# A change to a kernel

A Trainium2 kernel in raw Bass for eight cores. Each change is traced through the code before it is run; then its result is given, and at the end why.

## The inputs

From the reference program:

~~~python
kernel_name = 'mk_seq_postln_d1_jaxref_2048_7a1d29'
def setup_inputs(seed: int = 0):
    np.random.seed(seed)
    _w = jnp.asarray
    def _L0_attn_setup():
        import jax, jax.numpy as jnp
        import numpy as np
        B, T, D = (4, 2048, 2048)
        HS, NH, NG = (128, 16, 4)
        R = NH // NG
        key = jax.random.key(seed)
        ks = jax.random.split(key, 8)
        s = 0.02
        return {'x': jax.random.normal(ks[0], (B, T, D), dtype=jnp.float32), 'WQ': jax.random.normal(ks[1], (HS * NH, D), dtype=jnp.float32) * s, 'bQ': jax.random.normal(ks[2], (HS * NH,), dtype=jnp.float32) * s, 'WK': jax.random.normal(ks[3], (HS * NG, D), dtype=jnp.float32) * s, 'bK': jax.random.normal(ks[4], (HS * NG,), dtype=jnp.float32) * s, 'WV': jax.random.normal(ks[5], (HS * NG, D), dtype=jnp.float32) * s, 'bV': jax.random.normal(ks[6], (HS * NG,), dtype=jnp.float32) * s, 'proj': jax.random.normal(ks[7], (HS * NH, D), dtype=jnp.float32) * s}
    _L0_attn_in = _L0_attn_setup()
    def _L0_ffn_setup():
        import jax, jax.numpy as jnp
        import numpy as np
        B, S, H, I = (1, 64, 2048, 6144)
        def _quantized_matmul(x, w, scale):
            wq = w.astype(jnp.float8_e4m3fn).astype(x.dtype)
            y = jnp.einsum('bsi,io->bso', x, wq)
            return y * scale
        key = jax.random.key(seed)
        ks = jax.random.split(key, 7)
        return {'x': jax.random.normal(ks[0], (B, S, H), dtype=jnp.float32), 'gate_w': jax.random.normal(ks[1], (H, I), dtype=jnp.float32) * 0.02, 'up_w': jax.random.normal(ks[2], (H, I), dtype=jnp.float32) * 0.02, 'down_w': jax.random.normal(ks[3], (I, H), dtype=jnp.float32) * 0.02, 'gate_scale': jax.random.uniform(ks[4], (I,), dtype=jnp.float32, minval=0.5, maxval=1.5), 'up_scale': jax.random.uniform(ks[5], (I,), dtype=jnp.float32, minval=0.5, maxval=1.5), 'down_scale': jax.random.uniform(ks[6], (H,), dtype=jnp.float32, minval=0.5, maxval=1.5)}
    _L0_ffn_in = _L0_ffn_setup()
    _d = {
        "L0_attn_x": _L0_attn_in["x"],
        "L0_attn_WQ": _L0_attn_in["WQ"],
        "L0_attn_bQ": _L0_attn_in["bQ"],
        "L0_attn_WK": _L0_attn_in["WK"],
        "L0_attn_bK": _L0_attn_in["bK"],
        "L0_attn_WV": _L0_attn_in["WV"],
        "L0_attn_bV": _L0_attn_in["bV"],
        "L0_attn_proj": _L0_attn_in["proj"],
        "L0_ffn_gate_w": _L0_ffn_in["gate_w"],
        "L0_ffn_up_w": _L0_ffn_in["up_w"],
        "L0_ffn_down_w": _L0_ffn_in["down_w"],
        "L0_ffn_gate_scale": _L0_ffn_in["gate_scale"],
        "L0_ffn_up_scale": _L0_ffn_in["up_scale"],
        "L0_ffn_down_scale": _L0_ffn_in["down_scale"],
    }
    _x0 = _d["L0_attn_x"]
    _d["L0_attn_x"] = jax.random.normal(jax.random.fold_in(jax.random.key(seed), 1), (4, 2048, 2048), dtype=_x0.dtype)
    del _x0
    return _d
~~~

## The kernel

This version passes the check below. Parts that the changes do not touch are left out, as marked.

~~~python
import contextlib
import numpy as np
import ml_dtypes
import concourse.bass as bass
import concourse.mybir as mybir
from concourse.bass_utils import run_bass_kernel_spmd
from concourse.alu_op_type import AluOpType
AF = mybir.ActivationFunctionType
AX = mybir.AxisListType
F32 = mybir.dt.float32
BF16 = mybir.dt.bfloat16
I32 = mybir.dt.int32
ADD, SUB, MUL, MAXOP = AluOpType.add, AluOpType.subtract, AluOpType.mult, AluOpType.max
BAND, BOR = AluOpType.bitwise_and, AluOpType.bitwise_or
INV_SQRT_HS = 0.08838834764831845
B, T, D, I = 4, 2048, 2048, 6144
DC, IC, NQ, NTOK = D // 128, I // 128, 8, 1024
NCORES = 2 * B
CHUNKS = [[0, 3, 4, 7, 8, 11, 12, 15], [1, 2, 5, 6, 9, 10, 13, 14]]
EXT = [256 * (q + 1) for q in range(NQ)]
EXPBITS, HALFBIT = 0x7F800000, 0x00400000
SHIFT = float(2 ** 20)
MAGIC_MIN = 1.5 * 2.0 ** 14
PIECES = [(k, i, p) for i in range(2) for k in "gu" for p in range(2)]
NP_EARLY = len(PIECES)
STEP_P = []
# ... lines 27 to 33 left out
NPC = len(PIECES)
assert NPC == 288
ND_AT = [sum(1 for x in PIECES[:j + 1] if x[0] == "d") for j in range(NPC)]
PIECE = {x: j for j, x in enumerate(PIECES)}
NF0 = 42
SPILL = {x: j for j, x in enumerate((i, h) for i in range(IC) for h in range(2) if h or i >= NF0)}
NX = 96
KV_FIRST = {0: 0, 1: 16, 2: 64, 3: 80}
Q_FIRST = {0: 32, 1: 48}
SQN, XFN, WRN = 6, 4, 4
def phase_of(n):
    for sc, f in KV_FIRST.items():
        if f <= n < f + DC:
            return ("kv", sc, n - f)
    for h, f in Q_FIRST.items():
        if f <= n < f + DC:
            return ("q", h, n - f)
PHASES = [(0, "kv", 0, 0), (16, "kv", 1, 8), (32, "q", 0, 16), (48, "q", 1, 20), (64, "kv", 2, 24), (80, "kv", 3, 32)]
EVICT_AFTER = {f + DC - 1 + 5: (f, kind, k, e0) for f, kind, k, e0 in PHASES if f + DC - 1 + 5 < NX}
EVICT_END = PHASES[-1]
WQ_AT = {12 + (5 * w) // 4: w for w in range(DC)}
RND_A1 = {66: 1, 67: 1, 70: 1, 71: 1, 74: 1, 75: 1, 78: 1, 79: 1}
assert sum(RND_A1.values()) == NP_EARLY
NG = [(EXT[q] + 511) // 512 for q in range(NQ)]
GW = [[min(512, EXT[q] - 512 * g) for g in range(NG[q])] for q in range(NQ)]
G0 = [sum(NG[:q]) for q in range(NQ + 1)]
SCOL = [0, 512, 1024] + [0] * (NQ - 3)
PROJ_AT = [0, 0, 2, 3, 3, 4, 4, 0]
SCORE_AT = [3, None, 4, 5, 6, 7, None, None]
TURNS = [(k, q, g) for q in range(NQ) for k, g in [("p", g) for g in range(NG[q])] + [("z", -1)]]
TURNS = [(k, q - 1 if k == "z" else q, g) for k, q, g in TURNS if k == "p" or q] + [("z", NQ - 1, -1)]
TURN = {x: j for j, x in enumerate(TURNS)}
def build_program():
    nc = bass.Bass("TRN2", target_bir_lowering=False)
    dram = lambda n, s, d, k="ExternalInput": nc.dram_tensor(n, s, d, kind=k).ap()
    x_seq_t = dram("x_seq_t", [D, T], F32)
# ... lines 70 to 72 left out
    wkt = dram("wkt", [D, 512], F32)
    wvt = dram("wvt", [D, 512], F32)
# ... lines 75 to 87 left out
    sc_d = dram("sc_d", [48, 128, 2048], BF16, k="Internal")
# ... lines 89 to 91 left out
    BASE = 16512
    def at(n, kb, s, d):
        return nc.alloc_sbuf_tensor_at(n, s, d, offset=BASE + int(kb * 1024))
    def sem(n):
        return es.enter_context(nc.semaphore(n))
    BVI = at("BVI", 0, [128, 512], F32)
    QW = [at(f"QW{p}", 2 + 4 * p, [128, 1024], F32) for p in range(4)]
    QM = [at(f"QM{p}", 18 + 4 * p, [128, 1024], F32) for p in range(2)]
    WG = [at(f"WG{p}", 26 + 8 * p, [128, 2048], BF16) for p in range(2)]
    WU = [at(f"WU{p}", 30 + 8 * p, [128, 2048], BF16) for p in range(2)]
    KH = [at(f"KH{s}", 42 + 16 * s, [128, 2048], BF16) for s in range(4)]
    KL = [at(f"KL{s}", 46 + 16 * s, [128, 2048], BF16) for s in range(4)]
    VH = [at(f"VH{s}", 50 + 16 * s, [128, 2048], BF16) for s in range(4)]
    VL = [at(f"VL{s}", 54 + 16 * s, [128, 2048], BF16) for s in range(4)]
    WKR = [at(f"WKR{i}", 58 + 4 * i, [128, 512], F32) for i in range(WRN)]
    WVR = [at(f"WVR{i}", 60 + 4 * i, [128, 512], F32) for i in range(WRN)]
    WQH = at("WQH", 74, [128, DC * 512], BF16)
    WQL = at("WQL", 90, [128, DC * 512], BF16)
    WQX = [at("WQXa", 106, [128, 2048], F32), at("WQXb", 2, [128, 2048], F32)]
    WQT = at("WQT", 114, [128, 1024], F32)
    WQR = [at(f"WQR{i}", 118 + 2 * i, [128, 512], F32) for i in range(2)]
    QZ = at("QZ", 106, [128, 8 * 2 * 4 * 128], BF16)
    WKH = at("WKH", 122, [128, DC * 512], BF16)
    WKL = at("WKL", 138, [128, DC * 512], BF16)
    WVH = at("WVH", 154, [128, DC * 512], BF16)
    WVL = at("WVL", 170, [128, DC * 512], BF16)
    SQH = [at(f"SQH{i}", 186 + 2 * i, [128, 512], BF16) for i in range(SQN)]
    SQL = [at(f"SQL{i}", 187 + 2 * i, [128, 512], BF16) for i in range(SQN)]
    XF = [at(f"XF{i}", 198 + 2 * i, [128, 512], F32) for i in range(XFN)]
    PSH = at("PSH", 122, [128, 4 * D], BF16)
    PSL = at("PSL", 138, [128, 4 * D], BF16)
# ... lines 123 to 126 left out
    ZH = at("ZH", 180, [128, 512], BF16)
    ZL = at("ZL", 181, [128, 512], BF16)
    PT = [at(f"PT{i}", 182 + 2 * i, [128, 1024], BF16) for i in range(3)]
    MSK = [at(f"MSK{i}", 188 + i, [128, 512], BF16) for i in range(2)]
    ACC = at("ACC", 190, [128, D], F32)
    PRJ = [at(f"PRJ{i}", (2, 10, 18, 198)[i], [128, D], F32) for i in range(4)]
    R = [at(f"R{i}", 154 + 8 * i, [128, D], F32) for i in range(2)]
    XNH = [at(f"XNH{i}", 170 + 8 * i, [128, D], BF16) for i in range(2)]
    XNL = [at(f"XNL{i}", 174 + 8 * i, [128, D], BF16) for i in range(2)]
    XO = [at(f"XO{i}", 190 + 8 * i, [128, D], F32) for i in range(2)]
    XT = [at(f"XT{i}", 42 + 32 * i, [128, 4, 2, DC, 128], BF16) for i in range(2)]
    GS = [at(f"GS{i}", 190 + 2 * i, [128, 512], F32) for i in range(2)]
    FF = [at(f"FF{i}", 194 + 2 * i, [128, 512], F32) for i in range(2)]
    FO = [at(f"FO{i}", 198 + 2 * i, [128, 1024], BF16) for i in range(2)]
    DO = [at(f"DO{i}", 202 + 2 * i, [128, 1024], BF16) for i in range(2)]
    F0 = [at(f"F0_{i}", 106 + 2 * i, [128, 1024], BF16) for i in range(NF0)]
    WD = [at(f"WD{i}", 2 + 4 * i, [128, 2048], BF16) for i in range(6)]
    DSC = at("DSC", 26, [128, D], F32)
    Y = [at(f"Y{i}", 42 + 8 * i, [128, D], F32) for i in range(4)]
    F0T = at("F0T", 106 + 2 * NF0, [128, 1024 * (IC - NF0)], BF16)
    F1 = [at(f"F1_{g}", (74 if g < 4 else 106) + 8 * g, [128, 4096], BF16) for g in range(12)]
    TD = [at(f"TD{i}", 202 + 2 * i, [128, 512], F32) for i in range(2)]
    small = [BASE + 206 * 1024]
    def sm(n, cols, d=F32):
        t = nc.alloc_sbuf_tensor_at(n, [128, cols], d, offset=small[0])
        small[0] += -(-cols * (2 if d == BF16 else 4) // 32) * 32
        assert small[0] <= 229344
        return t
    IDB = sm("IDB", 128, BF16)
    GSC, USC = sm("GSC", IC), sm("USC", IC)
    BQR, BQ8, BQS, BK = sm("BQR", 16), sm("BQ8", 8), sm("BQS", 4), sm("BK", 4)
    NEGM = [sm(f"NEGM{i}", 1) for i in range(2)]
    RS = [sm(f"RS{i}", 4) for i in range(2)]
    RSUM = sm("RSUM", 1)
    RR = [sm(f"RR{i}", 1) for i in range(2)]
    STATS = sm("STATS", 96)
    MV, VE, SD, R0, T1, RSTD, NMR = [sm(n, 8) for n in ("MV", "VE", "SD", "R0", "T1", "RSTD", "NMR")]
    with contextlib.ExitStack() as st:
        PSA = st.enter_context(nc.psum_tensor("PSA", [128, 2048], F32))
        PSB = st.enter_context(nc.psum_tensor("PSB", [128, 2048], F32))
    with contextlib.ExitStack() as st:
        st.enter_context(nc.psum_tensor("PSA_again", [128, 2048], F32))
        TB = [st.enter_context(nc.psum_tensor(f"TB{i}", [128, 1024], BF16)) for i in range(4)]
    bank = [PSA[:, 512 * i:512 * (i + 1)] for i in range(4)] + [PSB[:, 512 * i:512 * (i + 1)] for i in range(4)]
    s_const, s_bqs, s_bvi, s_msk = sem("const_in"), sem("bq_summed"), sem("bv_scaled"), sem("mask_in")
    s_qw = [sem(f"ffn_raw_in{p}") for p in range(4)]
    s_qv, s_qd = sem("ffn_shifted"), sem("ffn_rounded")
    s_st = [sem(f"down_rounded_out{p}") for p in range(2)]
    s_xf = [sem(f"x_in{p}") for p in range(XFN)]
    s_xh, s_xl, s_xd = sem("x_hi"), sem("x_lo"), sem("x_used")
    s_wr = [sem(f"wkv_in{p}") for p in range(WRN)]
    s_wh, s_wl = sem("wkv_hi"), sem("wkv_lo")
    s_wq = [sem(f"wq_in{p}") for p in range(2)]
    s_wqa, s_wqr, s_wqh, s_wql = sem("wq_halved"), sem("wq_reduced"), sem("wq_hi"), sem("wq_lo")
    s_bk7, s_eh, s_el = sem("bank_summed"), sem("bank_hi"), sem("bank_lo")
    s_s, s_mx, s_ex, s_rr = sem("scores"), sem("max_ready"), sem("exp_done"), sem("rowsum_ready")
    s_ph, s_t, s_ev, s_pv = sem("p_split"), sem("pz_transposed"), sem("pzt_copied"), sem("pv_matmul")
    s_z, s_zh, s_zl = sem("z_scaled"), sem("z_hi"), sem("z_lo")
    s_pj = [sem(f"proj_in{p}") for p in range(4)]
    s_pa, s_psh, s_psl = sem("proj_added"), sem("proj_hi"), sem("proj_lo")
    s_xo = [sem(f"xo_in{p}") for p in range(2)]
    s_pm, s_ra, s_var, s_sd, s_rstd = sem("out_matmul"), sem("out_added"), sem("var_ready"), sem("std_ready"), sem("rstd_ready")
    s_nh, s_n1, s_nl = sem("xn_hi"), sem("xn_done"), sem("xn_lo")
    s_xt, s_xte = sem("xn_transposed"), sem("xt_copied")
    s_x1o = [sem(f"x1_out{p}") for p in range(2)]
    s_fo = [sem(f"f_out{p}") for p in range(2)]
    s_f0 = sem("f0_in")
    s_f1 = [sem(f"f1_in{p}") for p in range(12)]
    s_gm, s_um, s_gs, s_f, s_fh, s_fl = sem("gate_matmul"), sem("up_matmul"), sem("silu_done"), sem("f_done"), sem("f_hi"), sem("f_lo")
    s_wd = [sem(f"down_in{p}") for p in range(6)]
    s_dt, s_dm, s_de = sem("down_tile_used"), sem("down_matmul"), sem("down_read")
    s_yl, s_ds = sem("y_base_in"), sem("dsc_in")
    s_v2, s_sd2, s_r2, s_yn, s_yo = sem("var2_ready"), sem("std2_ready"), sem("rstd2_ready"), sem("y_done"), sem("y_out")
    proj_add = [3 * (j // 4) + max(j % 4 - 1, 0) for j in range(16)]
    proj_items = [(gg, k) for gg in range(4) for k in range(4)]
    def bank_done(e, f, kind, k, b):
        nb = 8 if kind == "kv" else 4
        if b == nb - 1:
            e.wait_ge(s_xd, f + DC)
        else:
            before = sum((7 if p[1] == "kv" else 3) for p in PHASES if p[0] < f)
            e.wait_ge(s_bk7, before + b + 1)
    def qz(q, hl, gg):
        o = ((q * 2 + hl) * 4 + gg) * 128
        return QZ[:, o:o + 128]
    def q_half(h, hl, oc):
        v = QZ[:].rearrange("p (q l g c) -> p q l g c", q=8, l=2, g=4)
        return v[:, 4 * h:4 * h + 4, hl, oc, :]
    def sy(e):
        for n in range(NX):
            kind, k, d = phase_of(n)
            if n < DC:
                if n >= WRN:
                    e.wait_ge(s_wl, n - WRN + 1)
                e.dma_start(out=WKR[n % WRN][:], in_=wkt[n * 128:(n + 1) * 128, :]).then_inc(s_wr[n % WRN], 16)
                e.dma_start(out=WVR[n % WRN][:], in_=wvt[n * 128:(n + 1) * 128, :]).then_inc(s_wr[n % WRN], 16)
            if n >= XFN:
                e.wait_ge(s_xl, n - XFN + 1)
            src = x_seq_t if kind == "kv" else x_own_t
            e.dma_start(out=XF[n % XFN][:], in_=src[d * 128:(d + 1) * 128, k * 512:(k + 1) * 512]
                        ).then_inc(s_xf[n % XFN], 16)
        e.wait_ge(s_xd, NX - 4)
        for i in range(2):
            e.dma_start(out=MSK[i][:], in_=masks[i]).then_inc(s_msk, 16)
        e.wait_ge(s_pa, 12)
        e.dma_start(out=XO[1][:], in_=x_own[1]).then_inc(s_xo[1], 16)
        e.wait_ge(s_psl, 4)
        e.dma_start(out=XO[0][:], in_=x_own[0]).then_inc(s_xo[0], 16)
        for t in range(NQ):
            if t + 2 < NQ:
                e.wait_ge(s_ra, 4 * (t + 1))
                e.dma_start(out=XO[t % 2][:], in_=x_own[t + 2]).then_inc(s_xo[t % 2], 16)
            e.wait_ge(s_n1, t + 1)
            e.dma_start(out=sc_x1[t], in_=R[t % 2][:]).then_inc(s_x1o[t % 2], 16)
        for (i, h), m in SPILL.items():
            e.wait_ge(s_fl, 2 * i + h + 1)
            e.dma_start(out=sc_f[h, i], in_=FO[m % 2][:]).then_inc(s_fo[m % 2], 16)
            if i == 46 and h == 1:
                e.wait_ge(s_qd, NPC)
                e.wait_ge(s_st[0], 16 * 48)
                e.wait_ge(s_st[1], 16 * 48)
                for dk in range(6):
                    e.dma_start(out=WD[dk][:], in_=sc_d[dk]).then_inc(s_wd[dk], 16)
                e.wait_ge(s_um, 2 * 47)
                e.dma_start(out=DSC[:], in_=dscb).then_inc(s_ds, 16)
        for m in range(2):
            e.wait_ge(s_fo[m], 16 * (len(SPILL) // 2))
        e.dma_start(out=F0T[:].rearrange("p (i c) -> p i c", c=1024),
                    in_=sc_f[0, NF0:IC].rearrange("i p c -> p i c")).then_inc(s_f0, 16)
        for dk in range(6, 96):
            h, c, g = dk // 48, dk // 12 % 4, dk % 12
            e.wait_ge(s_dt, dk - 5)
            e.dma_start(out=WD[dk % 6][:], in_=sc_d[dk % 48]).then_inc(s_wd[dk % 6], 16)
            if c == 0 and g == 6:
                if h:
                    e.wait_ge(s_yo, 64)
                for t in range(4):
                    e.dma_start(out=Y[t][:], in_=sc_x1[4 * h + t]).then_inc(s_yl, 16)
            if dk in (14, 18, 22, 26):
                f1_load(e, (dk - 14) // 4)
            if 36 + 4 + 6 <= dk < 54:
                f1_load(e, dk - 42)
            if dk == 53:
                y_out(e, 0)
        y_out(e, 1)
        e.wait_ge(s_yo, 128)
    def f1_load(e, g):
        e.dma_start(out=F1[g][:].rearrange("p (i c) -> p i c", c=1024),
                    in_=sc_f[1, 4 * g:4 * g + 4].rearrange("i p c -> p i c")).then_inc(s_f1[g], 16)
    def y_out(e, h):
        for t in range(4):
            e.wait_ge(s_yn, 4 * h + t + 1)
            e.dma_start(out=y[4 * h + t], in_=Y[t][:]).then_inc(s_yo, 16)
    def gp(e):
        for w in range(DC):
            if w < 2:
                e.wait_ge(s_xl, 9 + w)
            else:
                e.wait_ge(s_wqa, w - 1)
            e.dma_start(out=WQX[w % 2][:], in_=wqt[w * 128:(w + 1) * 128, :]).then_inc(s_wq[w % 2], 16)
        def load(j):
            k, i, p = PIECES[j]
            src = {"g": wgate, "u": wup, "d": wdown}[k]
            e.dma_start(out=QW[j % 4][:], in_=src[i][:, p * 1024:(p + 1) * 1024]).then_inc(s_qw[j % 4], 16)
        e.wait_ge(s_wqa, DC)
        for j in range(4):
            load(j)
        for j in range(NP_EARLY):
            e.wait_ge(s_qd, j + 1)
            if j + 4 < NP_EARLY:
                load(j + 4)
        for j in range(16):
            gg, r = j // 4, j % 4
            if j == 3:
                e.wait_ge(s_xl, NX)
            if j >= 4:
                e.wait_ge(s_pa, proj_add[j - 4] + 1)
            e.dma_start(out=PRJ[j % 4][:], in_=proj[(gg + 4 * r) * 128:(gg + 4 * r + 1) * 128, :]
                        ).then_inc(s_pj[j % 4], 16)
        e.wait_ge(s_pa, 12)
        for j in range(NP_EARLY, NP_EARLY + 4):
            load(j)
        for j in range(NP_EARLY, NPC):
            k, i, p = PIECES[j]
            e.wait_ge(s_qd, j + 1)
            if k == "d":
                m = ND_AT[j] - 1
                e.dma_start(out=sc_d[i][:, p * 1024:(p + 1) * 1024], in_=DO[m % 2][:]).then_inc(s_st[m % 2], 16)
            if j + 4 < NPC:
                load(j + 4)
    def ac(e):
        nv = [0]
        def shift(n, last):
            for j in range(nv[0], min(nv[0] + n, last)):
                e.wait_ge(s_qw[j % 4], 16 * (j // 4 + 1))
                if j >= 2:
                    e.wait_ge(s_qd, j - 1)
                e.activation(QM[j % 2][:], QW[j % 4][:], AF.Copy, bias=0.0, scale=SHIFT).then_inc(s_qv, 1)
            nv[0] = min(nv[0] + n, last)
        for dst, src in ((IDB, eyeb), (BQR, bq), (BK, bk), (GSC, gsc), (USC, usc), (BVI, bvb)):
            e.dma_start(out=dst[:], in_=src).then_inc(s_const, 16)
        def evict_hi(f, kind, k, e0):
            if kind == "kv":
                for b in range(8):
                    bank_done(e, f, kind, k, b)
                    if b < 4:
                        e.activation(KH[k][:, b * 512:(b + 1) * 512], bank[b], AF.Identity,
                                     bias=BK[:, b:b + 1], scale=1.0).then_inc(s_eh, 1)
                    else:
                        e.activation(VH[k][:, (b - 4) * 512:(b - 3) * 512], bank[b], AF.Copy).then_inc(s_eh, 1)
            else:
                if k == 0:
                    e.wait_ge(s_bqs, 1)
                for oc in range(4):
                    bank_done(e, f, kind, k, oc)
                    e.activation(q_half(k, 0, oc), bank[4 * k + oc].rearrange("p (a b) -> p a b", b=128),
                                 AF.Identity, bias=BQS[:, oc:oc + 1], scale=1.0).then_inc(s_eh, 1)
        for n in range(NX):
            if n < DC:
                e.wait_ge(s_wr[n % WRN], 32 * (n // WRN + 1))
                e.activation(WKH[:, n * 512:(n + 1) * 512], WKR[n % WRN][:], AF.Copy)
                e.activation(WVH[:, n * 512:(n + 1) * 512], WVR[n % WRN][:], AF.Copy).then_inc(s_wh, 1)
            e.wait_ge(s_xf[n % XFN], 16 * (n // XFN + 1))
            if n >= SQN:
                e.wait_ge(s_xd, n - SQN + 1)
            e.activation(SQH[n % SQN][:], XF[n % XFN][:], AF.Copy).then_inc(s_xh, 1)
            if n - 1 in WQ_AT:
                w = WQ_AT[n - 1]
                e.wait_ge(s_wqr, w + 1)
                e.activation(WQH[:, w * 512:(w + 1) * 512], WQR[w % 2][:], AF.Copy).then_inc(s_wqh, 1)
            if n in EVICT_AFTER:
                e.wait_ge(s_const, 96)
                evict_hi(*EVICT_AFTER[n])
# ... lines 360 to 364 left out
        def expo(q):
            e.wait_ge(s_mx, q + 1)
            if q >= 2:
                e.wait_ge(s_ph, G0[q - 1])
                e.wait_ge(s_rr, q - 1)
            for g in range(NG[q]):
                w = GW[q][g]
                o = SCOL[q] + g * 512
                e.activation(P32[q % 2][:, g * 512:g * 512 + w], PSA[:, o:o + w], AF.Exp, bias=NEGM[q % 2][:],
                             scale=1.0, accum_out=RS[q % 2][:, g:g + 1]).then_inc(s_ex, 1)
        def pt_copy(q, g):
            n, j, w = G0[q] + g, TURN["p", q, g], GW[q][g]
            e.wait_ge(s_t, j + 1)
            if n >= 3:
                e.wait_ge(s_pv, n - 2)
            e.activation(PT[n % 3][:, 0:2 * w], TB[j % 2][:, 0:2 * w], AF.Copy).then_inc(s_ev, 1)
        def zt_copy(q):
            j = TURN["z", q, -1]
            e.wait_ge(s_t, j + 1)
            e.activation(QZ[:, q * 1024:(q + 1) * 1024], TB[j % 2][:], AF.Copy).then_inc(s_ev, 1)
        for q in range(3):
            expo(q)
        for q in range(NQ):
# ... lines 388 to 394 left out
            for gg, k in proj_items[sum(PROJ_AT[:q]):sum(PROJ_AT[:q + 1])]:
                if k == 2:
                    e.wait_ge(s_pa, 3 * gg + 3)
                    e.activation(PSH[:, gg * D:(gg + 1) * D], ACC[:], AF.Copy).then_inc(s_psh, 1)
            if q:
                zt_copy(q - 1)
            e.wait_ge(s_z, q + 1)
            e.activation(ZH[:], Z32[:], AF.Copy).then_inc(s_zh, 1)
        zt_copy(7)
        def xt_copy(t, k):
            e.wait_ge(s_xt, 4 * t + k + 1)
            dst = XT[t // 4][:, t % 4, k // 2, 8 * (k % 2):8 * (k % 2) + 8, :]
            e.activation(dst, TB[k][:].rearrange("p (a b) -> p a b", b=128), AF.Copy).then_inc(s_xte, 1)
        def norm(t):
            rs, nm = RSTD[:, t % 2:t % 2 + 1], NMR[:, t % 2:t % 2 + 1]
            e.wait_ge(s_rstd, t + 1)
            if t >= 2:
                e.wait_ge(s_xt, 4 * (t - 1))
            e.activation(XNH[t % 2][:], R[t % 2][:], AF.Identity, bias=nm, scale=rs).then_inc(s_nh, 1)
            e.activation(R[t % 2][:], R[t % 2][:], AF.Identity, bias=nm, scale=rs).then_inc(s_n1, 1)
        for t in range(NQ):
            if t:
                xt_copy(t - 1, 0)
                xt_copy(t - 1, 1)
            e.wait_ge(s_var, t + 1)
            e.activation(SD[:, t % 2:t % 2 + 1], VE[:, t % 2:t % 2 + 1], AF.Sqrt).then_inc(s_sd, 1)
            if t:
                xt_copy(t - 1, 2)
                xt_copy(t - 1, 3)
            norm(t)
        def silu(k):
            i, h = k // 2, k % 2
            e.wait_ge(s_gm, k + 1)
            if k >= 2:
                e.wait_ge(s_f, k - 1)
            e.activation(GS[h][:], bank[4 * (i % 2) + h], AF.Silu, scale=GSC[:, i:i + 1]).then_inc(s_gs, 1)
        def f_hi(k):
            i, h = k // 2, k % 2
            e.wait_ge(s_f, k + 1)
            m = SPILL.get((i, h))
            if m is not None and m >= 2:
                e.wait_ge(s_fo[m % 2], 16 * (m // 2))
            if k == 48:
                e.wait_ge(s_x1o[0], 64)
                e.wait_ge(s_x1o[1], 64)
            e.activation(f_slot(i, h)[:, 0:512], FF[h][:], AF.Copy).then_inc(s_fh, 1)
        e.wait_ge(s_pa, 12)
        shift(1, NPC)
        for k in range(4):
            xt_copy(7, k)
        for i in range(IC + 1):
            if i:
                silu(2 * i - 2)
                silu(2 * i - 1)
                shift(1, NPC if i == IC else min(STEP_P[i] + 1, NPC))
                f_hi(2 * i - 2)
                f_hi(2 * i - 1)
            if i < IC:
                shift(STEP_P[i] + 1 - nv[0], NPC)
        for h in range(2):
            for t in range(4):
                n = 4 * h + t
                e.wait_ge(s_v2, n + 1)
                e.activation(SD[:, 4 + t:5 + t], VE[:, 4 + t:5 + t], AF.Sqrt).then_inc(s_sd2, 1)
                e.wait_ge(s_r2, n + 1)
                e.activation(Y[t][:], Y[t][:], AF.Identity, bias=NMR[:, 4 + t:5 + t], scale=RSTD[:, 4 + t:5 + t]
                             ).then_inc(s_yn, 1)
    def f_slot(i, h):
        m = SPILL.get((i, h))
        return F0[i] if m is None else FO[m % 2]
    def dv(e):
        nr = [0]
        def rnd(n):
            for j in range(nr[0], nr[0] + n):
# ... lines 469 to 477 left out
                else:
                    out = (WG if k == "g" else WU)[i % 2][:, p * 1024:(p + 1) * 1024]
                    if i >= 2:
                        e.wait_ge(s_gm if k == "g" else s_um, 2 * (i - 1))
                e.tensor_scalar(mi, mi, EXPBITS, HALFBIT, BAND, BOR)
                e.drain()
                e.scalar_tensor_tensor(w[:], m[:], MAGIC_MIN, w[:], MAXOP, SUB)
                e.drain()
                e.scalar_tensor_tensor(out, m[:], MAGIC_MIN, w[:], MAXOP, SUB).then_inc(s_qd, 1)
            nr[0] += n
        def evict_lo(f, kind, k, e0):
            if kind == "kv":
                for b in range(8):
                    e.wait_ge(s_eh, e0 + b + 1)
                    if b < 4:
                        e.scalar_tensor_tensor(KL[k][:, b * 512:(b + 1) * 512], bank[b], BK[:, b:b + 1],
                                               KH[k][:, b * 512:(b + 1) * 512], ADD, SUB).then_inc(s_el, 1)
                    else:
                        o = (b - 4) * 512
                        e.tensor_tensor(VL[k][:, o:o + 512], bank[b], VH[k][:, o:o + 512], SUB).then_inc(s_el, 1)
            else:
                for oc in range(4):
                    e.wait_ge(s_eh, e0 + oc + 1)
                    e.scalar_tensor_tensor(q_half(k, 1, oc), bank[4 * k + oc].rearrange("p (a b) -> p a b", b=128),
                                           BQS[:, oc:oc + 1], q_half(k, 0, oc), ADD, SUB).then_inc(s_el, 1)
        def wq_lo(w):
            e.wait_ge(s_wqh, w + 1)
            e.tensor_tensor(WQL[:, w * 512:(w + 1) * 512], WQR[w % 2][:], WQH[:, w * 512:(w + 1) * 512], SUB
                            ).then_inc(s_wql, 1)
        for n in range(NX):
            if n < DC:
                sl = slice(n * 512, (n + 1) * 512)
                e.wait_ge(s_wh, n + 1)
                e.tensor_tensor(WKL[:, sl], WKR[n % WRN][:], WKH[:, sl], SUB)
                e.tensor_tensor(WVL[:, sl], WVR[n % WRN][:], WVH[:, sl], SUB).then_inc(s_wl, 1)
            e.wait_ge(s_xh, n + 1)
            e.tensor_tensor(SQL[n % SQN][:], XF[n % XFN][:], SQH[n % SQN][:], SUB).then_inc(s_xl, 1)
            if n - 2 in WQ_AT:
                wq_lo(WQ_AT[n - 2])
# ... lines 517 to 539 left out
        def rowmax(q):
            e.wait_ge(s_s, q + 1)
            if q >= 2:
                e.wait_ge(s_ex, G0[q - 1])
            e.tensor_reduce(NEGM[q % 2][:], PSA[:, SCOL[q]:SCOL[q] + EXT[q]], AX.X, MAXOP, negate=True
                            ).then_inc(s_mx, 1)
        def p_split(q):
            for g in range(NG[q]):
# ... lines 548 to 552 left out
                e.drain()
                e.tensor_tensor(PLl[:, sl], P32[q % 2][:, sl], PHh[:, sl], SUB).then_inc(s_ph, 1)
            e.tensor_reduce(RSUM[:], RS[q % 2][:, 0:NG[q]], AX.X, ADD)
            e.drain()
# ... lines 557 to 560 left out
        def proj_step(gg, k):
# ... lines 562 to 570 left out
            else:
                e.wait_ge(s_psh, gg + 1)
                sl = slice(gg * D, (gg + 1) * D)
                e.tensor_tensor(PSL[:, sl], ACC[:], PSH[:, sl], SUB).then_inc(s_psl, 1)
            e.drain()
        rowmax(0)
# ... lines 577 to 579 left out
        for q in range(NQ):
# ... lines 581 to 594 left out
            e.wait_ge(s_zh, q + 1)
            e.tensor_tensor(ZL[:], Z32[:], ZH[:], SUB).then_inc(s_zl, 1)
        def newton(c, done):
            cc = slice(c, c + 1)
# ... lines 599 to 607 left out
            e.drain()
            e.scalar_tensor_tensor(NMR[:, cc], MV[:, 0:1], -1.0, RSTD[:, cc], MUL, MUL).then_inc(done, 1)
        def xn_lo(t):
            e.wait_ge(s_n1, t + 1)
            if t >= 2:
                e.wait_ge(s_xt, 4 * (t - 1))
            e.tensor_tensor(XNL[t % 2][:], R[t % 2][:], XNH[t % 2][:], SUB).then_inc(s_nl, 1)
        for t in range(NQ):
            e.wait_ge(s_xo[t % 2], 16 * (t // 2 + 1))
            if t >= 2:
                e.wait_ge(s_x1o[t % 2], 16 * (t // 2))
            for c in range(4):
                sl = slice(c * 512, (c + 1) * 512)
                e.wait_ge(s_pm, 4 * t + c + 1)
                e.tensor_tensor(R[t % 2][:, sl], bank[c], XO[t % 2][:, sl], ADD).then_inc(s_ra, 1)
                e.drain()
                e.bn_stats(STATS[:, 6 * c:6 * c + 6], R[t % 2][:, sl])
# ... lines 625 to 632 left out
        for i in range(IC + 1):
            if i:
# ... lines 635 to 644 left out
                for k in (2 * i - 2, 2 * i - 1):
                    h = k % 2
                    f = f_slot(i - 1, h)
                    e.wait_ge(s_fh, k + 1)
                    e.tensor_tensor(f[:, 512:1024], FF[h][:], f[:, 0:512], SUB).then_inc(s_fl, 1)
            if i < IC:
                rnd(STEP_P[i] - nr[0])
        for h in range(2):
            if h == 0:
                e.wait_ge(s_ds, 16)
                for m in range(2):
                    e.wait_ge(s_st[m], 16 * 48)
            e.wait_ge(s_yl, 64 * (h + 1))
            for c in range(4):
                sl = slice(c * 512, (c + 1) * 512)
                for t in range(4):
                    if t == 3:
                        e.wait_ge(s_dt, h * 48 + c * 12 + 12)
                    else:
                        e.wait_ge(s_dm, 3 * (4 * h + c) + t + 1)
                    e.tensor_tensor(TD[t % 2][:], bank[d_bank(c) + t], DSC[:, sl], MUL).then_inc(s_de, 1)
                    e.drain()
                    e.tensor_tensor(Y[t][:, sl], Y[t][:, sl], TD[t % 2][:], ADD)
                    e.drain()
                    e.bn_stats(STATS[:, 24 * t + 6 * c:24 * t + 6 * c + 6], Y[t][:, sl])
                    if c == 3:
                        e.drain()
                        e.bn_aggr(MV[:, 0:2], STATS[:, 24 * t:24 * t + 24])
                        e.drain()
                        e.tensor_single_scalar(VE[:, 4 + t:5 + t], MV[:, 1:2], 1e-5, ADD).then_inc(s_v2, 1)
                        e.wait_ge(s_sd2, 4 * h + t + 1)
                        e.drain()
                        newton(4 + t, s_r2)
    def d_bank(c):
        return 4 * (c % 2)
    def z_bank(q):
        return PSB[:, 1024 + 512 * (q % 2):1536 + 512 * (q % 2)]
    def pe(e):
        for n in range(NX):
            kind, k, d = phase_of(n)
            f, _, _, e0 = [p for p in PHASES if p[0] <= n][-1]
            if n < DC:
                e.wait_ge(s_wl, n + 1)
            if kind == "q":
                e.wait_ge(s_wql, d + 1)
            e.wait_ge(s_xl, n + 1)
            xh, xl = SQH[n % SQN], SQL[n % SQN]
            st, sp = d == 0, d == DC - 1
            if kind == "kv":
                for oc in range(4):
                    if st and k:
                        e.wait_ge(s_el, {1: 0, 2: 16, 3: 24}[k] + oc + 1)
                    sl = slice(d * 512 + oc * 128, d * 512 + (oc + 1) * 128)
                    e.matmul(bank[oc], WKH[:, sl], xh[:], start=st, stop=False)
                    e.matmul(bank[oc], WKH[:, sl], xl[:], start=False, stop=False)
                    mm = e.matmul(bank[oc], WKL[:, sl], xh[:], start=False, stop=sp)
                    if sp:
                        mm.then_inc(s_bk7, 1)
                wh, wl = WVH[:, d * 512:(d + 1) * 512], WVL[:, d * 512:(d + 1) * 512]
                for ss in range(4):
                    if st and k:
                        e.wait_ge(s_el, {1: 4, 2: 20, 3: 28}[k] + ss + 1)
                    sl = slice(ss * 128, (ss + 1) * 128)
                    e.matmul(bank[4 + ss], xh[:, sl], wh, start=st, stop=False)
                    e.matmul(bank[4 + ss], xh[:, sl], wl, start=False, stop=False)
                    mm = e.matmul(bank[4 + ss], xl[:, sl], wh, start=False, stop=sp)
                    if ss == 3:
                        mm.then_inc(s_xd, 1)
                    elif sp:
                        mm.then_inc(s_bk7, 1)
            else:
                for oc in range(4):
# ... lines 717 to 723 left out
                    if oc == 3:
                        mm.then_inc(s_xd, 1)
                    elif sp:
                        mm.then_inc(s_bk7, 1)
        def scores(q):
            if q == 0:
# ... lines 730 to 732 left out
            if q >= 3:
                e.wait_ge(s_ex, G0[2] if q == 3 else G0[q])
            for g in range(NG[q]):
                w, o = GW[q][g], SCOL[q] + 512 * g
# ... lines 737 to 745 left out
                if last:
                    e.matmul(out, IDB[:], MSK[q % 2][:, 0:w], start=False, stop=True).then_inc(s_s, 1)
        def turn_free(j):
            if j >= 2:
                e.wait_ge(s_ev, j - 1)
        def p_transpose(q, g):
            n, j, w = G0[q] + g, TURN["p", q, g], GW[q][g]
            e.wait_ge(s_ph, n + 1)
            if n == 0:
                e.wait_ge(s_el, 40)
            turn_free(j)
            tb = TB[j % 2]
            for k, src in enumerate((PHh, PLl)):
                for b in range(w // 128):
                    mm = e.transpose(tb[:, k * w + b * 128:k * w + (b + 1) * 128],
                                     src[:, g * 512 + b * 128:g * 512 + (b + 1) * 128], IDB[:])
            mm.then_inc(s_t, 1)
        def values(q, g):
            n, w = G0[q] + g, GW[q][g]
# ... lines 765 to 769 left out
            for j in range(nj):
# ... lines 771 to 774 left out
                mm = e.matmul(out, pl, vh, start=False, stop=g == NG[q] - 1 and j == nj - 1)
            mm.then_inc(s_pv, 1)
        def z_transpose(q):
            j = TURN["z", q, -1]
            e.wait_ge(s_zl, q + 1)
            turn_free(j)
            tb = TB[j % 2]
            for k, src in enumerate((ZH, ZL)):
                for gg in range(4):
                    mm = e.transpose(tb[:, (k * 4 + gg) * 128:(k * 4 + gg + 1) * 128],
                                     src[:, gg * 128:(gg + 1) * 128], IDB[:])
            mm.then_inc(s_t, 1)
        scores(0)
        scores(1)
# ... lines 789 to 801 left out
        def project(t):
# ... lines 803 to 806 left out
            for c in range(4):
                if t:
                    e.wait_ge(s_ra, 4 * (t - 1) + c + 1)
                for gg in range(4):
# ... lines 811 to 814 left out
                    mm = e.matmul(bank[c], zl, PSH[:, o:o + 512], start=False, stop=gg == 3)
                mm.then_inc(s_pm, 1)
        def xn_transpose(t):
            for k in range(4):
# ... lines 819 to 829 left out
                for j in range(8):
                    d = 8 * (k % 2) + j
                    mm = e.transpose(TB[k][:, j * 128:(j + 1) * 128], src[:, d * 128:(d + 1) * 128], IDB[:])
                mm.then_inc(s_xt, 1)
        for t in range(NQ):
            project(t)
# ... lines 836 to 839 left out
        def gate_up(i, k, halves):
            wt = (WG, WU)[k][i % 2]
            e.wait_ge(s_qd, PIECE["gu"[k], i, 1] + 1)
            b = [bank[4 * (i % 2) + 2 * k + h].rearrange("p (a b) -> p a b", b=128) for h in range(2)]
            for h in halves:
                if i == 0:
                    e.wait_ge(s_ra, 32)
                    e.wait_ge(s_xte, 16 * (h + 1))
                elif i == 1:
                    e.wait_ge(s_xte, 32)
                else:
                    e.wait_ge((s_gs, s_f)[k], 2 * (i - 2) + h + 1)
            for d in range(DC):
                w = wt[:, d * 128:(d + 1) * 128]
                for h in halves:
                    e.matmul(b[h], w, XT[h][:, :, 0, d, :], start=d == 0, stop=False)
                    mm = e.matmul(b[h], w, XT[h][:, :, 1, d, :], start=False, stop=d == DC - 1)
                    if d == DC - 1:
                        mm.then_inc((s_gm, s_um)[k], 1)
        gate_up(0, 0, [0])
        gate_up(0, 1, [0])
        xn_transpose(7)
        gate_up(0, 0, [1])
        gate_up(0, 1, [1])
        for i in range(1, IC):
            gate_up(i, 0, [0, 1])
            gate_up(i, 1, [0, 1])
        for h in range(2):
            for c in range(4):
                b0 = d_bank(c)
                if h == 0 and c < 2:
                    e.wait_ge(s_gs, 94 + 2 * c)
                    e.wait_ge(s_f, 94 + 2 * c)
                else:
                    e.wait_ge(s_de, 16 * h + 4 * (c - 1))
                for g in range(12):
                    dk = h * 48 + c * 12 + g
                    e.wait_ge(s_wd[dk % 6], 16 * (dk // 6 + 1))
                    if c == 0 and h:
                        e.wait_ge(s_f1[g], 16)
                    for ii in range(4):
                        i = 4 * g + ii
                        if h == 0 and c == 0:
                            e.wait_ge(s_fl, 2 * i + 1)
                            if i == NF0:
                                e.wait_ge(s_f0, 16)
                        f, o = (F1[g], ii * 1024) if h else (F0[i], 0) if i < NF0 else (F0T, (i - NF0) * 1024)
                        w = WD[dk % 6][:, ii * 512:(ii + 1) * 512]
                        for t in range(4):
# ... lines 889 to 892 left out
                            if i == IC - 1 and t < 3:
                                mm.then_inc(s_dm, 1)
                    mm.then_inc(s_dt, 1)
    with nc.Block() as blk:
        blk.tensor(pe)
# ... lines 898 to 905 left out
    wkt = np.ascontiguousarray(WK.T)
    wvt = np.ascontiguousarray(WV.T)
    prj = np.ascontiguousarray(PRJ)
    def by_column(w):
        return w.reshape(DC, 128, IC, 128).transpose(2, 1, 0, 3).reshape(IC, 128, 2048)
# ... lines 911 to 943 left out
def assemble_output(results):
    Y = np.zeros((B, T, D), dtype=np.float32)
    for core, res in enumerate(results):
        b, m = core // 2, core % 2
        yc = np.asarray(res["y"]).reshape(NQ, 128, D)
        for lq, j in enumerate(CHUNKS[m]):
            Y[b, j * 128:(j + 1) * 128] = yc[lq]
    return Y
# ... lines 952 to 968 left out
~~~

## The check

Each version is built for the chip and then run in the instruction-level simulator with its race detector on. The run must end, and the outputs must be finite and agree with the reference within bounds. A version can fail by a data race, a semaphore race, a deadlock, NaN or inf, wrong values, a read of memory that it has not written, or a refusal by the build. The simulator fills memory that was never written with NaN and refuses most reads of bytes that still belong to an earlier tile.

## Change 1, to the kernel above

~~~diff
--- before.py
+++ after.py
@@ -145,6 +145,8 @@
     Y = [at(f"Y{i}", 42 + 8 * i, [128, D], F32) for i in range(4)]
     F0T = at("F0T", 106 + 2 * NF0, [128, 1024 * (IC - NF0)], BF16)
     F1 = [at(f"F1_{g}", (74 if g < 4 else 106) + 8 * g, [128, 4096], BF16) for g in range(12)]
+    WDL = WD[0:2] + [at(f"WDL{i}", 106 + 4 * i, [128, 2048], BF16) for i in range(8)] + \
+        [at(f"WDL{i}", 34 + 4 * (i - 8), [128, 2048], BF16) for i in range(8, 10)]
     TD = [at(f"TD{i}", 202 + 2 * i, [128, 512], F32) for i in range(2)]
     small = [BASE + 206 * 1024]
     def sm(n, cols, d=F32):
@@ -175,6 +177,7 @@
     s_xf = [sem(f"x_in{p}") for p in range(XFN)]
     s_xh, s_xl, s_xd = sem("x_hi"), sem("x_lo"), sem("x_used")
     s_wr = [sem(f"wkv_in{p}") for p in range(WRN)]
+    s_wv0, s_wk0 = sem("wv0_in"), sem("wk0_split")
     s_wh, s_wl = sem("wkv_hi"), sem("wkv_lo")
     s_wq = [sem(f"wq_in{p}") for p in range(2)]
     s_wqa, s_wqr, s_wqh, s_wql = sem("wq_halved"), sem("wq_reduced"), sem("wq_hi"), sem("wq_lo")
@@ -194,6 +197,7 @@
     s_f1 = [sem(f"f1_in{p}") for p in range(12)]
     s_gm, s_um, s_gs, s_f, s_fh, s_fl = sem("gate_matmul"), sem("up_matmul"), sem("silu_done"), sem("f_done"), sem("f_hi"), sem("f_lo")
     s_wd = [sem(f"down_in{p}") for p in range(6)]
+    s_wl3 = sem("last_down_in")
     s_dt, s_dm, s_de = sem("down_tile_used"), sem("down_matmul"), sem("down_read")
     s_yl, s_ds = sem("y_base_in"), sem("dsc_in")
     s_v2, s_sd2, s_r2, s_yn, s_yo = sem("var2_ready"), sem("std2_ready"), sem("rstd2_ready"), sem("y_done"), sem("y_out")
@@ -215,6 +219,9 @@
     def sy(e):
         for n in range(NX):
             kind, k, d = phase_of(n)
+            if n == 0:
+                e.dma_start(out=WKR[0][:], in_=wkt[0:128, :]).then_inc(s_wr[0], 16)
+                continue
             if n < DC:
                 if n >= WRN:
                     e.wait_ge(s_wl, n - WRN + 1)
@@ -253,7 +260,7 @@
             e.wait_ge(s_fo[m], 16 * (len(SPILL) // 2))
         e.dma_start(out=F0T[:].rearrange("p (i c) -> p i c", c=1024),
                     in_=sc_f[0, NF0:IC].rearrange("i p c -> p i c")).then_inc(s_f0, 16)
-        for dk in range(6, 96):
+        for dk in range(6, 86):
             h, c, g = dk // 48, dk // 12 % 4, dk % 12
             e.wait_ge(s_dt, dk - 5)
             e.dma_start(out=WD[dk % 6][:], in_=sc_d[dk % 48]).then_inc(s_wd[dk % 6], 16)
@@ -268,16 +275,25 @@
                 f1_load(e, dk - 42)
             if dk == 53:
                 y_out(e, 0)
+            if dk >= 64 and dk < 74:
+                e.dma_start(out=WDL[dk - 62][:], in_=sc_d[dk - 26]).then_inc(s_wl3, 16)
         y_out(e, 1)
-        e.wait_ge(s_yo, 128)
+        e.wait_ge(s_yo, 16 * 11)
     def f1_load(e, g):
         e.dma_start(out=F1[g][:].rearrange("p (i c) -> p i c", c=1024),
                     in_=sc_f[1, 4 * g:4 * g + 4].rearrange("i p c -> p i c")).then_inc(s_f1[g], 16)
     def y_out(e, h):
         for t in range(4):
-            e.wait_ge(s_yn, 4 * h + t + 1)
-            e.dma_start(out=y[4 * h + t], in_=Y[t][:]).then_inc(s_yo, 16)
+            if h and t == 3:
+                for c in range(4):
+                    sl = slice(c * 512, (c + 1) * 512)
+                    e.wait_ge(s_yn, 8 + c)
+                    e.dma_start(out=y[7][:, sl], in_=Y[3][:, sl]).then_inc(s_yo, 16)
+            else:
+                e.wait_ge(s_yn, 4 * h + t + 1)
+                e.dma_start(out=y[4 * h + t], in_=Y[t][:]).then_inc(s_yo, 16)
     def gp(e):
+        e.dma_start(out=WVR[0][:], in_=wvt[0:128, :]).then_inc(s_wv0, 16)
         for w in range(DC):
             if w < 2:
                 e.wait_ge(s_xl, 9 + w)
@@ -323,6 +339,8 @@
                     e.wait_ge(s_qd, j - 1)
                 e.activation(QM[j % 2][:], QW[j % 4][:], AF.Copy, bias=0.0, scale=SHIFT).then_inc(s_qv, 1)
             nv[0] = min(nv[0] + n, last)
+        e.dma_start(out=XF[0][:], in_=x_seq_t[0:128, 0:512]).then_inc(s_xf[0], 16)
+        e.activation(SD[:, 0:1], SD[:, 0:1], AF.Copy, bias=0.0, scale=0.0)
         for dst, src in ((IDB, eyeb), (BQR, bq), (BK, bk), (GSC, gsc), (USC, usc), (BVI, bvb)):
             e.dma_start(out=dst[:], in_=src).then_inc(s_const, 16)
         def evict_hi(f, kind, k, e0):
@@ -342,14 +360,17 @@
                     e.activation(q_half(k, 0, oc), bank[4 * k + oc].rearrange("p (a b) -> p a b", b=128),
                                  AF.Identity, bias=BQS[:, oc:oc + 1], scale=1.0).then_inc(s_eh, 1)
         for n in range(NX):
-            if n < DC:
-                e.wait_ge(s_wr[n % WRN], 32 * (n // WRN + 1))
+            if n < DC and n:
+                e.wait_ge(s_wr[n % WRN], 32 * (n // WRN + 1) - (16 if n % WRN == 0 else 0))
                 e.activation(WKH[:, n * 512:(n + 1) * 512], WKR[n % WRN][:], AF.Copy)
                 e.activation(WVH[:, n * 512:(n + 1) * 512], WVR[n % WRN][:], AF.Copy).then_inc(s_wh, 1)
             e.wait_ge(s_xf[n % XFN], 16 * (n // XFN + 1))
             if n >= SQN:
                 e.wait_ge(s_xd, n - SQN + 1)
             e.activation(SQH[n % SQN][:], XF[n % XFN][:], AF.Copy).then_inc(s_xh, 1)
+            if n == 0:
+                e.wait_ge(s_wv0, 16)
+                e.activation(WVH[:, 0:512], WVR[0][:], AF.Copy).then_inc(s_wh, 1)
             if n - 1 in WQ_AT:
                 w = WQ_AT[n - 1]
                 e.wait_ge(s_wqr, w + 1)
@@ -457,8 +478,10 @@
                 e.wait_ge(s_v2, n + 1)
                 e.activation(SD[:, 4 + t:5 + t], VE[:, 4 + t:5 + t], AF.Sqrt).then_inc(s_sd2, 1)
                 e.wait_ge(s_r2, n + 1)
-                e.activation(Y[t][:], Y[t][:], AF.Identity, bias=NMR[:, 4 + t:5 + t], scale=RSTD[:, 4 + t:5 + t]
-                             ).then_inc(s_yn, 1)
+                for c in range(4 if n == 7 else 1):
+                    sl = slice(c * 512, (c + 1) * 512) if n == 7 else slice(0, D)
+                    e.activation(Y[t][:, sl], Y[t][:, sl], AF.Identity, bias=NMR[:, 4 + t:5 + t],
+                                 scale=RSTD[:, 4 + t:5 + t]).then_inc(s_yn, 1)
     def f_slot(i, h):
         m = SPILL.get((i, h))
         return F0[i] if m is None else FO[m % 2]
@@ -505,6 +528,16 @@
             e.tensor_tensor(WQL[:, w * 512:(w + 1) * 512], WQR[w % 2][:], WQH[:, w * 512:(w + 1) * 512], SUB
                             ).then_inc(s_wql, 1)
         for n in range(NX):
+            if n == 0:
+                e.wait_ge(s_wr[0], 16)
+                e.tensor_copy(WKH[:, 0:512], WKR[0][:])
+                e.drain()
+                e.tensor_tensor(WKL[:, 0:512], WKR[0][:], WKH[:, 0:512], SUB).then_inc(s_wk0, 1)
+                e.wait_ge(s_xh, 1)
+                e.tensor_tensor(SQL[0][:], XF[0][:], SQH[0][:], SUB).then_inc(s_xl, 1)
+                e.wait_ge(s_wh, 1)
+                e.tensor_tensor(WVL[:, 0:512], WVR[0][:], WVH[:, 0:512], SUB).then_inc(s_wl, 1)
+                continue
             if n < DC:
                 sl = slice(n * 512, (n + 1) * 512)
                 e.wait_ge(s_wh, n + 1)
@@ -658,7 +691,9 @@
             for c in range(4):
                 sl = slice(c * 512, (c + 1) * 512)
                 for t in range(4):
-                    if t == 3:
+                    if h and c == 3:
+                        e.wait_ge(s_dt, 84 + t + 1)
+                    elif t == 3:
                         e.wait_ge(s_dt, h * 48 + c * 12 + 12)
                     else:
                         e.wait_ge(s_dm, 3 * (4 * h + c) + t + 1)
@@ -683,7 +718,9 @@
         for n in range(NX):
             kind, k, d = phase_of(n)
             f, _, _, e0 = [p for p in PHASES if p[0] <= n][-1]
-            if n < DC:
+            if n == 0:
+                e.wait_ge(s_wk0, 1)
+            elif n < DC:
                 e.wait_ge(s_wl, n + 1)
             if kind == "q":
                 e.wait_ge(s_wql, d + 1)
@@ -700,6 +737,8 @@
                     mm = e.matmul(bank[oc], WKL[:, sl], xh[:], start=False, stop=sp)
                     if sp:
                         mm.then_inc(s_bk7, 1)
+                if n == 0:
+                    e.wait_ge(s_wl, 1)
                 wh, wl = WVH[:, d * 512:(d + 1) * 512], WVL[:, d * 512:(d + 1) * 512]
                 for ss in range(4):
                     if st and k:
@@ -864,6 +903,20 @@
         for i in range(1, IC):
             gate_up(i, 0, [0, 1])
             gate_up(i, 1, [0, 1])
+        def last_chunk(b0):
+            for t in range(4):
+                for i in range(IC):
+                    g, ii = i // 4, i % 4
+                    if t == 0 and ii == 0:
+                        if g < 2:
+                            e.wait_ge(s_wd[g], 16 * 15)
+                        elif g == 2:
+                            e.wait_ge(s_wl3, 160)
+                    w = WDL[g][:, ii * 512:(ii + 1) * 512]
+                    o = ii * 1024 + t * 128
+                    e.matmul(bank[b0 + t], F1[g][:, o:o + 128], w, start=i == 0, stop=False)
+                    mm = e.matmul(bank[b0 + t], F1[g][:, o + 512:o + 640], w, start=False, stop=i == IC - 1)
+                mm.then_inc(s_dt, 1)
         for h in range(2):
             for c in range(4):
                 b0 = d_bank(c)
@@ -872,6 +925,9 @@
                     e.wait_ge(s_f, 94 + 2 * c)
                 else:
                     e.wait_ge(s_de, 16 * h + 4 * (c - 1))
+                if h and c == 3:
+                    last_chunk(b0)
+                    continue
                 for g in range(12):
                     dk = h * 48 + c * 12 + g
                     e.wait_ge(s_wd[dk % 6], 16 * (dk // 6 + 1))
~~~

### Trace

1. Hunks in order.
- `WDL`: twelve tiles, `WD[0:2]`, eight at 106+4i KiB, two at 34 and 38 KiB.
- Semaphores `s_wv0`, `s_wk0`, `s_wl3`.
- `sy`, n=0: only `WKR[0]` is loaded, then `continue`.
- `sy` down loop ends at 85; dk 64..73 also loads `WDL[dk-62]`; final `s_yo` wait is 176.
- `y_out`: the last tile goes out in four column slices.
- `gp`: loads `WVR[0]` on `s_wv0`.
- `ac`: loads `XF[0]`, then a Copy on `SD[:, 0:1]` in place; n=0 order changed; last normalisation split in four.
- `dv`: n=0 path rewritten; last chunk waits on `s_dt`.
- `pe`: n=0 waits split; `last_chunk` replaces h=1, c=3.

2. `WDL` space. The eight tiles are 4 KiB each, so they cover 106..138 KiB. `F1` for g>=4 begins at 106+32=138, and g<4 covers 74..106, so neither is touched. `F0[0..15]` also covers 106..138. Does a load overwrite `F0` before its last read? The first such load is at dk=64, after `e.wait_ge(s_dt, dk - 5)`, that is 59. Half 0 accounts for 48 counts, so its reads of `F0` are complete. The tiles at 34 and 38 lie over `WG[1]`/`WU[1]`, whose last PE reads precede all down matmuls in PE order; `DSC` is 26..34. That `s_dt` wait closes it.

3. `WDL` contents. dk=64 gives `WDL[2]` from `sc_d[38]`; dk=73 gives `WDL[11]` from `sc_d[47]`. dk=84 and 85 put `sc_d[36]` and `[37]` in `WD[0]` and `WD[1]`. Chunk 3 needs pieces 36..47 in that order, so the list matches. For dk=84 the wait is `s_dt` >= 79, which counts tile 78, the former user of `WD[0]`. `s_wd[0]` reaches 16*(84//6+1)=240 and `s_wd[1]` the same; the wait is `16 * 15`=240. `s_wl3` receives ten full increments and is awaited at 160, so only the complete total passes, and sharing one semaphore does no harm.

4. `last_chunk`. Banks are `d_bank(3)`=4 through 7. The PE waits `s_de` >= 16+8=24, which is half 0 (16) plus c=0 and c=1 of half 1; c=1 was the last user of banks 4..7. `s_dt` stands at 84 beforehand, and each t adds one at its final matmul. The Vector side waits 85, 86, 87, 88. Matmuls complete in program order, as the Trainium skill says on TensorE, so the count means bank 4+t is finished. The PE then writes other banks only. For t=3 of c=2 the old formula gives 48+24+12=84, still met by tile 83. No `s_dm` wait remains for the removed increments. `F1` was awaited through `s_f1` at c=0, and hi at o with lo at o+512 matches `f[:, 0:512]` and `f[:, 512:1024]`.

5. Output. At n=7 four activations raise `s_yn` from 7 to 11. `y_out` waits 8, 9, 10, 11 and sends slice c; later activations write other columns. The number of DMAs is 4+3+4=11, so 176 is reachable. At dk=54 the wait for 64 sees only half 0's four. Closed by counts.

6. n=0 loads. `WKR[0]` gives `s_wr[0]` 16; n=4 adds 32, total 48. The wait at n=4 is 32*2-16=48, at n=8 it is 80, at n=12 it is 112, each equal to the total. Buffers 1..3 keep 32 per use. n=4 is issued only after `s_wl` >= 1, raised by the `WVL` subtraction, which follows the Vector reads of `WKR[0]` and the ScalarE read of `WVR[0]` through `s_wh`. `XF[0]` is refilled at n=6 after `s_xl` >= 1; that increment follows `s_xh`. `s_xf[0]` gets 16 from the ScalarE queue, then 16 per reuse.

7. n=0 order. Could it lock? ScalarE waits `s_xf[0]`, writes `SQH[0]`, waits `s_wv0`, writes `WVH`. Vector waits `s_wr[0]`, copies `WKH`, drains, writes `WKL`, waits `s_xh`, then `s_wh`. PE waits `s_wk0`, `s_xl`, and before `wh` waits `s_wl` >= 1. None waits on a later event. The drain separates the `WKH` write from its read. The Vector `continue` skips the tail of its loop for n=0; lines 517 to 539 are left out, so whether that tail had n=0 work is not settled here. No printed constant places an item there.

8. The added ScalarE warm-up: `e.activation(SD[:, 0:1], SD[:, 0:1], AF.Copy, bias=0.0, scale=0.0)`. Who writes `SD` before it? `SD` comes from the `sm` list with its own column range. Its printed writers are the Sqrt activations into `SD[:, t % 2:t % 2 + 1]` after the attention phase, and `SD[:, 4 + t:5 + t]` at the end. The only DMAs queued on ScalarE ahead of it fill `XF[0]`; the constants fill `IDB`, `BQR`, `BK`, `GSC`, `USC`, `BVI`. There is no wait in front of the activation, so even an unseen later initialiser on another engine would not order it. It therefore reads 128 floats that nothing has written.

9. Does the zero scale make the read harmless? The Trainium skill has ACTIVATE compute func(scale * in + bias), so the operand is still read, and NaN times 0 is NaN. The result is overwritten by the Sqrt at t=0 before `newton` could need it, so outputs would not carry it. The read itself remains, and the check counts a read of unwritten memory as a failure.

10. Weighing. The down-chunk rewrite, split output and n=0 reordering close by counts. The `SD` read happens as ScalarE's first activation on every core and every schedule. Forecast: the run is stopped at that uninitialised read; if it were tolerated, a NaN report at the same instruction is the nearest alternative, and otherwise the version would pass.

Verdict before the run: it reads memory that it has not written, or goes out of bounds (chance of passing: 10 in 100).

### Result

The version read memory that it had not written, or went out of bounds.

~~~text
RuntimeError: Attempt to read data for sbuf tensor SD_238 (id: 201) accessed memory that's uninitialized
~~~

## Trying a fix

Step 8 found this fault: the message's `SD_238` is the tile `SD`, which the warm-up `e.activation(SD[:, 0:1], SD[:, 0:1], ...)` reads with no writer or wait before it. A repair that keeps this read must supply written input and an ordering; a private tile also leaves the Sqrt column alone.

~~~diff
--- before.py
+++ after.py
@@ -164,4 +164,5 @@
     STATS = sm("STATS", 96)
     MV, VE, SD, R0, T1, RSTD, NMR = [sm(n, 8) for n in ("MV", "VE", "SD", "R0", "T1", "RSTD", "NMR")]
+    WARM = sm("WARM", 2)
     with contextlib.ExitStack() as st:
         PSA = st.enter_context(nc.psum_tensor("PSA", [128, 2048], F32))
@@ -178,5 +179,5 @@
     s_xh, s_xl, s_xd = sem("x_hi"), sem("x_lo"), sem("x_used")
     s_wr = [sem(f"wkv_in{p}") for p in range(WRN)]
-    s_wv0, s_wk0 = sem("wv0_in"), sem("wk0_split")
+    s_wv0, s_wk0, s_warm = sem("wv0_in"), sem("wk0_split"), sem("warm_set")
     s_wh, s_wl = sem("wkv_hi"), sem("wkv_lo")
     s_wq = [sem(f"wq_in{p}") for p in range(2)]
@@ -341,5 +342,6 @@
             nv[0] = min(nv[0] + n, last)
         e.dma_start(out=XF[0][:], in_=x_seq_t[0:128, 0:512]).then_inc(s_xf[0], 16)
-        e.activation(SD[:, 0:1], SD[:, 0:1], AF.Copy, bias=0.0, scale=0.0)
+        e.wait_ge(s_warm, 1)
+        e.activation(WARM[:, 1:2], WARM[:, 0:1], AF.Copy, bias=0.0, scale=0.0)
         for dst, src in ((IDB, eyeb), (BQR, bq), (BK, bk), (GSC, gsc), (USC, usc), (BVI, bvb)):
             e.dma_start(out=dst[:], in_=src).then_inc(s_const, 16)
@@ -487,4 +489,5 @@
         return F0[i] if m is None else FO[m % 2]
     def dv(e):
+        e.memset(WARM[:, 0:1], 0.0).then_inc(s_warm, 1)
         nr = [0]
         def rnd(n):
~~~

The Vector memset writes column 0 before `s_warm` lets ScalarE read it, and column 1 has no other user, so the uninitialised read is closed. The small tiles ended 1632 bytes into their area; `WARM` makes 1664 of 1888. The memset waits on nothing, so no cycle arises. What remains is a fault hidden behind the first read, above all Vector work in the left-out lines that the `continue` at n = 0 skips. Chance of passing: 85 in 100.

The patched version passed the check.

The run confirms that `WARM`, the memset and the `s_warm` wait cure the fault, and that nothing hidden behind it fails this check; the patched version was not run on a chip. The warm-up stays. ScalarE's activation and the constant loads after it now wait for a Vector memset. The forecast's doubt about the skipped Vector work rested on left-out lines; no fault showed there.

## Why change 1 failed

The check's own rule, printed under "The check", decides the case: memory that is read must have been written. Before the change, the printed lines wrote `SD` by the Sqrt activations alone, each from `VE` behind `s_var` or `s_v2`, and ScalarE never took `SD` as an input.

On a chip the stale value would reach only `SD` column 0, which the Sqrt at t=0 overwrites on the same engine; `newton`, partly left out, is started in the printed lines only after a Sqrt. So likely only the checker objects; the failing version was not run on a chip.

The trace in hindsight. The forecast was right, and step 8 decided it. Recounted and holding: 11 output DMAs give 176, `s_wl3` 160, `s_wd` 240, `s_dt` 85 to 88, `s_wr[0]` 48, 80, 112. Step 6 is wrong in one place: it has `XF[0]` refilled at n=6, but `XFN` is 4 (6 is `SQN`), so `XF[n % XFN]` refills it at n=4. The wait that step quotes, `s_xl` >= 1, is the one the code places at n=4, so its conclusion stands. Step 7 left open the Vector loop's tail, partly in left-out lines; the patched version keeps the same `continue`, so under this check the doubt is settled. Step 9 was careful that the outputs need not carry the value, as far as the printed lines go.

To carry over. When a change adds a warm-up or dummy instruction, find the write that precedes its input operand and what orders the read after that write; a zero scale or an unused result does not stop a float operand being read.
